# A change to a kernel

A Trainium2 kernel in Tile for eight cores. Each change is traced through the code before it is run; then its result is given, and at the end why.

## The inputs

From the reference program:

~~~python
kernel_name = 'mk_conv_preact_d2_conv_nchw256_746050'
~~~

The reference program's inputs, by name, type and shape, before any split over the cores:

~~~text
x: bfloat16 [8, 256, 128, 128]
L0_conv_Wp: bfloat16 [512, 256]
L0_conv_bp: bfloat16 [512]
L0_conv_Wm: bfloat16 [256, 256]
L0_conv_bm: bfloat16 [256]
L0_conv_alpha: bfloat16 [1]
L0_conv_beta: bfloat16 [1]
L1_conv_w1: bfloat16 [16, 256]
L1_conv_w2: bfloat16 [256, 16]
~~~

## The kernel

This version passes the check below. Parts that the changes do not touch are left out, as marked.

~~~python
import numpy as np
from concourse import mybir
import concourse.bass as bass
from concourse.libnrt import get_dma_mask_from_physical, PhysicalAddress, logical_to_physical_core_id
BF = mybir.dt.bfloat16
F32 = mybir.dt.float32
ACTF = mybir.ActivationFunctionType
ALU = mybir.AluOpType
# ... lines 9 to 15 stand in the diff
def _route(arm, rank):
    dst = logical_to_physical_core_id(arm.logical - arm.logical % 8 + rank, 0, trn_type="TRN2")
    pa = PhysicalAddress.from_phys(dst, node_id=arm.node_id_4)
    return pa, get_dma_mask_from_physical(arm.pa.phys, dst)
def _send(cc, arm, targets, src, sem):
    dsts = []
    for rank, ap in targets:
        pa, mask = _route(arm, rank)
        dsts.append(bass.Dst(ap, rid=pa.rid, pnc=pa.pnc, write_sem=sem.sem if hasattr(sem, "sem") else sem))
    cc.remote_dma_fused([bass.RemoteDMATransfer(dma_engine_mask=mask, src=src, dsts=dsts)])
def kernel(tc, ins, outs):
# ... lines 27 to 32 left out
    V, A, P, G = nc.vector, nc.scalar, nc.tensor, nc.gpsimd
    groups = [list(range(8))]
    pid = nc.sync.partition_id()
    is0 = nc.sync.snap(pid == 0)
    with ExitStack() as es:
        def pool(name, bufs):
            return es.enter_context(tc.sbuf_pool(name=name, bufs=bufs))
        def ppool(name, bufs):
# ... lines 41 to 48 stand in the diff
        oh_p = pool("oh", 5)
        land_p = pool("land", 3)
        w = pool("w", 2)
        u = pool("u", 1)
        sm = pool("sm", 2)
        ps_sim = ppool("ps_sim", 2)
        ps_bt = ppool("ps_bt", 2)
        ps_mm = ppool("ps_mm", 2)
# ... lines 57 to 59 left out
        eyeb_np = np.eye(128, dtype=np.float32)
        grp_np = np.kron(np.eye(16), np.ones((8, 8))).astype(np.float32)
        b32_np = np.kron(np.eye(4), np.ones((32, 32))).astype(np.float32)
        cmask_np = np.zeros((128, 2, 2), np.float32)
        for pch in range(128):
            cmask_np[pch, (pch // 32) // 2, (pch // 32) % 2] = 1
        par_np = np.zeros((128, 4), np.float32)
# ... lines 67 to 69 left out
        ex_np = np.zeros((128, 128), np.float32)
        ex_np[0:16] = grp_np[0:128:8]
        cst = np.concatenate([eyeb_np, grp_np, b32_np, cmask_np.reshape(128, 4), par_np, ex_np], axis=1)
        cst_sb = const.tile([128, 520], F32, name="cst_sb")
        nc.sync.dma_start(out=cst_sb[:], in_=nc.inline_tensor(cst, name="cst_all")[:, :])
        idf = cst_sb[:, 0:128]
        grp = cst_sb[:, 128:256]
        cmask = cst_sb[:, 384:388].rearrange("p (a b) -> p a b", a=2)
        exp16 = cst_sb[0:16, 392:520]
        par = cst_sb[:, 388:392]
        idb = const.tile([128, 128], BF, name="idb")
# ... lines 81 to 89 stand in the diff
        wmst = stg[:, 1, 0:512].rearrange("p (g c) -> p g c", g=2)
        nc.scalar.dma_start(out=wmst, in_=Wm.rearrange("(g p) c -> p g c", p=128))
        w1st = stg[0:16, 2, 0:256]
        nc.scalar.dma_start(out=w1st, in_=w1[:, :])
        w2st = stg[:, 3, 0:32].rearrange("p (g c) -> p g c", g=2)
        nc.scalar.dma_start(out=w2st, in_=w2.rearrange("(g p) c -> p g c", p=128))
        bst = const.tile([128, 2], BF, name="bst")
        nc.scalar.dma_start(out=bst[:], in_=bm.rearrange("(g p) -> p g", p=128))
        bpp_st = const.tile([128, 2], BF, name="bpp_st")
# ... lines 99 to 102 left out
        nc.scalar.dma_start(out=bpv_st, in_=bp.rearrange("(o d) -> o d", o=1).to_broadcast([128, 512]))
        ab_st = const.tile([128, 2], BF, name="ab_st")
        nc.scalar.dma_start(out=ab_st[:, 0:1], in_=alpha.rearrange("(o f) -> o f", o=1).to_broadcast([128, 1]))
        nc.scalar.dma_start(out=ab_st[:, 1:2], in_=beta.rearrange("(o f) -> o f", o=1).to_broadcast([128, 1]))
        bmc = const.tile([128, 2], F32, name="bmc")
        V.tensor_copy(out=bmc[:], in_=bst[:])
        bpp = const.tile([128, 2], F32, name="bpp")
        V.tensor_copy(out=bpp[:], in_=bpp_st[:])
        bpv = const.tile([128, 4, 32], F32, name="bpv")
        bpv5 = bpv_st.rearrange("p (g f t j) -> p g f t j", g=4, f=2, t=2)
        V.tensor_scalar(out=bpv[:], in0=bpv5[:, :, 0, 1, :], scalar1=par[:, 0:1], scalar2=None, op0=ALU.mult)
        V.scalar_tensor_tensor(out=bpv[:], in0=bpv5[:, :, 1, 1, :], scalar=par[:, 1:2], in1=bpv[:], op0=ALU.mult, op1=ALU.add)
        abf = const.tile([128, 2], F32, name="abf")
        V.tensor_copy(out=abf[:], in_=ab_st[:])
        WpT = const.tile([128, 2, 2, 8, 32], BF, name="WpT")
        for g in range(4):
            pt = ps_bt.tile([128, 4, 128], BF, name="bt_ps")
            for a in range(2):
                P.transpose(pt[:, a, :], wst[:, g, 128 * a:128 * a + 128], idb[:])
# ... lines 122 to 125 left out
        WmT = const.tile([128, 2, 256], BF, name="WmT")
        for a in range(2):
            pt = ps_bt.tile([128, 4, 128], BF, name="bt_ps")
            for g in range(2):
                P.transpose(pt[:, g, :], wmst[:, g, 128 * a:128 * a + 128], idb[:])
            V.tensor_copy(out=WmT[:, a, :], in_=pt[:, 0:2, :].rearrange("p g d -> p (g d)"))
        w1T = const.tile([128, 2, 16], F32, name="w1T")
        w2T = const.tile([16, 2, 128], F32, name="w2T")
        pt = ps_bt.tile([128, 4, 128], BF, name="bt_ps")
        for a in range(2):
            P.transpose(pt[:, a, 0:16], w1st[:, 128 * a:128 * a + 128], idb[0:16, 0:16])
            P.transpose(pt[0:16, 2 + a, :], w2st[:, a, :], idb[:])
        V.tensor_copy(out=w1T[:], in_=pt[:, 0:2, 0:16])
# ... lines 139 to 145 stand in the diff
        V.memset(lnk[:], 10 * float(np.log(2.0)))
        S = {}
        NPIX = 1.0 / (8 * 128 * 128)
        def group_stats(mean, src4, r_):
            V.tensor_scalar(out=mean, in0=src4[:, 0:2], scalar1=NPIX, scalar2=None, op0=ALU.mult)
            t2 = sm.tile([128, 2], F32, name="gs_t2")
            V.scalar_tensor_tensor(out=t2[:], in0=mean, scalar=-1.0, in1=mean, op0=ALU.mult, op1=ALU.mult)
            V.scalar_tensor_tensor(out=t2[:], in0=src4[:, 2:4], scalar=NPIX, in1=t2[:], op0=ALU.mult, op1=ALU.add)
            V.tensor_scalar(out=t2[:], in0=t2[:], scalar1=0.0, scalar2=1e-5, op0=ALU.max, op1=ALU.add)
            A.activation(t2[:], t2[:], ACTF.Ln)
            A.activation(r_, t2[:], ACTF.Exp, scale=-0.5)
        ev = {}
        def at(slot, phase, fn, *args):
# ... lines 159 to 207 stand in the diff
            for R in range(8):
# ... lines 209 to 219 stand in the diff
            P.matmul(pss[:, 0:4], lhsT=exp16, rhs=d["s4g"][:], start=True, stop=True)
            s4 = sm.tile([128, 4], F32, name="s4")
            V.tensor_copy(out=s4[:], in_=pss[:, 0:4])
            mean = sm.tile([128, 2], F32, name="mean1")
            rr = d["rr"] = sm.tile([128, 2], F32, name="rr1")
            group_stats(mean[:], s4[:], rr[:])
            mm = d["mm"] = sm.tile([128, 2, 2], BF, name="mm")
            V.tensor_copy(out=mm[:, 0, :], in_=mean[:])
            V.tensor_tensor(out=mm[:, 1, :], in0=mean[:], in1=mm[:, 0, :], op=ALU.subtract)
        def r3(n):
            d = S[n]
            Ws = d["Ws"] = w.tile([128, 2, 512], BF, name="Ws")
            for a in range(2):
                V.tensor_scalar(out=Ws[:, a, :], in0=WpT[:, a].rearrange("p t f j -> p (t f j)"), scalar1=d["rr"][:, a:a + 1], scalar2=None, op0=ALU.mult)
        def r4(n):
            d = S[n]
            Ws, mm, pb = d["Ws"], d["mm"], d["pb"]
            psb = ps_s.tile([128, 512], F32, name="small")
            for g in range(2):
                for a in range(2):
                    P.matmul(psb[:, 2 * g:2 * g + 2], lhsT=Ws[:, a, 128 * g:128 * g + 128], rhs=mm[:, :, a], start=(a == 0 and g == 0), stop=(a == 1), skip_group_check=True)
            for h in range(2):
                for a in range(2):
                    P.matmul(psb[:, 256:512], lhsT=mm[:, h, a:a + 1].to_broadcast([128, 128]), rhs=Ws[:, a, 256:512], start=False, stop=(h == 1 and a == 1), skip_group_check=True)
            bpc = d["bpc"] = sm.tile([128, 2], F32, name="bpc")
            pb2 = psb[:, 0:4].rearrange("p (g h) -> p g h", g=2)
            V.tensor_tensor(out=bpc[:], in0=bpp[:], in1=pb2[:, :, 0], op=ALU.subtract)
            V.tensor_tensor(out=bpc[:], in0=bpc[:], in1=pb2[:, :, 1], op=ALU.subtract)
            bsel = d["bsel"] = w.tile([128, 4, 32], F32, name="bsel")
            pv = psb[:, 256:512].rearrange("p (g f j) -> p g f j", g=4, f=2)
            V.scalar_tensor_tensor(out=bsel[:], in0=pv[:, :, 0, :], scalar=par[:, 2:3], in1=bpv[:], op0=ALU.mult, op1=ALU.add)
            V.scalar_tensor_tensor(out=bsel[:], in0=pv[:, :, 1, :], scalar=par[:, 3:4], in1=bsel[:], op0=ALU.mult, op1=ALU.add)
        def r5(n):
            d = S[n]
            Ws, bpc, pb = d["Ws"], d["bpc"], d["pb"]
# ... lines 255 to 318 stand in the diff
                    P.matmul(psq[:, 8 * q + 4 * g:8 * q + 4 * g + 4], lhsT=ysq[:, g, 128 * q:128 * q + 128], rhs=b32[:, 0:128:32], start=(q == 0 and g == 0), stop=True, skip_group_check=True)
            inv = d["inv", b] = sm.tile([128, 32], F32, name="inv")
            V.tensor_scalar(out=inv[:], in0=psq[:, 0:32], scalar1=1e-24, scalar2=float(2.0 ** 20), op0=ALU.max, op1=ALU.mult)
            A.activation(inv[:], inv[:], ACTF.Ln)
# ... lines 323 to 332 stand in the diff
            pq = d.pop(("sim", t))
            if t % 4 == 0:
                d["mx", t // 4] = sm.tile([128, 32], F32, name="mx")
            if t % 2 == 0:
                d["oh", t // 2] = oh_p.tile([128, 2, 512], BF, name="oh")
            mx, oh = d["mx", t // 4], d["oh", t // 2]
            j = 8 * (t % 4)
            V.tensor_reduce(out=mx[:, j:j + 8].rearrange("p (g f) -> p g f", f=2), in_=pq[:].rearrange("p (g s f) -> p g f s", g=4, f=2), axis=AX.X, op=ALU.max)
            mxb = mx[:, j:j + 8].rearrange("p (g o f) -> p g o f", g=4, o=1).to_broadcast([128, 4, 64, 2])
# ... lines 342 to 354 stand in the diff
            d = S[n]
            z = d["z", b] = sm.tile([128, 32], F32, name="z")
            V.tensor_tensor(out=z[:], in0=d.pop(("mx", b))[:], in1=d.pop(("inv", b))[:], op=ALU.mult)
            V.tensor_scalar(out=z[:], in0=z[:], scalar1=abf[:, 1:2], scalar2=-80.0, op0=ALU.add, op1=ALU.max)
            A.activation(z[:], z[:], ACTF.Exp, scale=-1.0)
        def z2(n, b):
            d = S[n]
            z = d.pop(("z", b))
            mv = d["mv", b] = sm.tile([128, 32], BF, name="mv")
            V.tensor_scalar(out=z[:], in0=z[:], scalar1=1.0, scalar2=None, op0=ALU.add)
            with nc.allow_low_precision("bf16 weights"):
                V.reciprocal(out=mv[:], in_=z[:])
        def mul(n, pr):
            d = S[n]
            mv = d["mv", pr // 2]
            t2 = pr % 2
            E_ = G if pr in POOLMUL else V
            mvb = mv[:, 16 * t2:16 * t2 + 16].rearrange("p (g o f) -> p g o f", g=8, o=1).to_broadcast([128, 8, 64, 2])
            ov = d["oh", pr][:].rearrange("p t (g s f) -> p (t g) s f", g=4, f=2)
# ... lines 374 to 381 stand in the diff
            if t % 4 == 0:
                d["BT", t // 4] = bt_p.tile([128, 4, 512], BF, name="BT")
            pag, pbt, oh, yv = d["pag"], d["pbt"], d["oh", pr], d["yv", pr]
# ... lines 385 to 493 stand in the diff
            for R in range(8):
                P.matmul(pss[:, 0:6], lhsT=d["every2"][:, R, :], rhs=idf[0:6, 0:6], start=(R == 0), stop=(R == 7))
            s6 = d["s6"] = sm.tile([128, 6], F32, name="s6")
            V.tensor_copy(out=s6[:], in_=pss[:, 0:6])
        def f2(n):
            d = S[n]
            s6 = d["s6"]
            psg = ps_s.tile([128, 512], F32, name="small")
            P.matmul(psg[:, 0:4], lhsT=grp, rhs=s6[:, 0:4], start=True, stop=True)
            mean = d["mean2"] = sm.tile([128, 2], F32, name="mean2")
            rr = d["rr2"] = sm.tile([128, 2], F32, name="rr2")
            group_stats(mean[:], psg, rr[:])
        def f3(n):
            d = S[n]
            s6, mean, rr = d["s6"], d["mean2"], d["rr2"]
            yc = sm.tile([128, 2], F32, name="yc")
            V.scalar_tensor_tensor(out=yc[:], in0=s6[:, 4:6], scalar=1.0 / 128, in1=mean[:], op0=ALU.mult, op1=ALU.subtract)
            V.tensor_tensor(out=yc[:], in0=yc[:], in1=rr[:], op=ALU.mult)
            psh = ps_s.tile([128, 512], F32, name="small")
            for a in range(2):
                P.matmul(psh[0:16, 0:1], lhsT=w1T[:, a, :], rhs=yc[:, a:a + 1], start=(a == 0), stop=(a == 1))
            h = d["h"] = sm.tile([16, 1], F32, name="h")
            V.tensor_scalar(out=h[:], in0=psh[0:16, 0:1], scalar1=0.0, scalar2=None, op0=ALU.max)
        def f4(n):
            d = S[n]
            psz = ps_s.tile([128, 512], F32, name="small")
            for a in range(2):
                P.matmul(psz[:, a:a + 1], lhsT=w2T[:, a, :], rhs=d["h"][:], start=(a == 0), stop=True, skip_group_check=True)
            sg = d["sg"] = sm.tile([128, 2], F32, name="sg")
            V.tensor_scalar(out=sg[:], in0=psz[:, 0:2], scalar1=-1.0, scalar2=80.0, op0=ALU.mult, op1=ALU.min)
            A.activation(sg[:], sg[:], ACTF.Exp)
        def f5(n):
            d = S[n]
            xt, sg, rr, mean = d["xt"], d["sg"], d["rr2"], d["mean2"]
            V.tensor_scalar(out=sg[:], in0=sg[:], scalar1=1.0, scalar2=None, op0=ALU.add)
            V.reciprocal(out=sg[:], in_=sg[:])
            V.tensor_tensor(out=sg[:], in0=sg[:], in1=rr[:], op=ALU.mult)
            Ac = sm.tile([128, 2], F32, name="Ac")
# ... lines 532 to 582 stand in the diff
                at(T + t - 1, 1, sim, n, t)
                at(T + t, 2, maxeq, n, t)
                at(T + 5 + t, 6, scat, n, t)
            for pr in range(8):
                at(T + 2 * pr + 2, 5, yval, n, pr)
                at(T + 4 * (pr // 2) + 4 + pr % 2, 5, mul, n, pr)
# ... lines 589 to 611 stand in the diff
                    fn(*args)
~~~

## The check

Each version is built for the chip and then run in the instruction-level simulator with its race detector on. The run must end, and the outputs must be finite and agree with the reference within bounds. A version can fail by a data race, a semaphore race, a deadlock, NaN or inf, wrong values, a read of memory that it has not written, or a refusal by the build. The simulator fills memory that was never written with NaN and refuses most reads of bytes that still belong to an earlier tile. Tile gives a tile its slot at its first write; tiles of one tag take their slots in the order in which the code first writes them, while other ready work may be reordered; a deadlock over slots is found when the kernel is built.

## Change 1, to the kernel above

~~~diff
--- before.py
+++ after.py
@@ -9,7 +9,7 @@
 AX = mybir.AxisListType
 NARM = 128
 def input_shard_spec():
-    return {"x": (None, None, ("core_a", "core_b", "hbm"), None)}
+    return {"x": (None, None, ("core_a", "core_b"), "hbm")}
 def _phys(arm, rank):
     tgt = arm.logical - arm.logical % 8 + rank
     return logical_to_physical_core_id(tgt, 0 if NARM == 128 else arm.logical // 128, trn_type="TRN2")
@@ -41,8 +41,8 @@
             return es.enter_context(tc.psum_pool(name=name, bufs=bufs))
         const = pool("const", 1)
         xp = pool("xp", 5)
+        ro_p = pool("ro", 2)
         yp_p = pool("yp", 2)
-        xf_p = pool("xf", 3)
         sq_p = pool("sq", 2)
         bt_p = pool("bt", 7)
         yv_p = pool("yv", 5)
@@ -81,9 +81,15 @@
         V.tensor_copy(out=idb[:], in_=idf)
         b32 = const.tile([128, 128], BF, name="b32")
         V.tensor_copy(out=b32[:], in_=cst_sb[:, 256:384])
-        dm = const.tile([128, 8], F32, name="dm")
-        eye8 = nc.inline_tensor(np.eye(8, dtype=np.float32), name="eye8")
-        nc.sync.dma_start(out=dm[:], in_=eye8[bass.ds(pid, 1), :].to_broadcast([128, 8]))
+        dm = const.tile([128, 2], F32, name="dm")
+        dg_np = np.zeros((8, 2), np.float32)
+        for r in range(8):
+            if r % 2 == r // 4:
+                dg_np[r, (r // 2) % 2] = 1
+        dgt = nc.inline_tensor(dg_np, name="dgt")
+        nc.sync.dma_start(out=dm[:], in_=dgt[bass.ds(pid, 1), :].to_broadcast([128, 2]))
+        pv_ = nc.vector.partition_id()
+        hb = nc.vector.snap(pv_ % 2)
         stg = land_p.tile([128, 7, 1024], BF, name="land")
         wst = stg[:, 0, 0:1024].rearrange("p (g c) -> p g c", g=4)
         nc.scalar.dma_start(out=wst, in_=Wp.rearrange("(g p) c -> p g c", p=128))
@@ -139,7 +145,7 @@
         V.tensor_copy(out=w2T[:], in_=pt[0:16, 2:4, :])
         Tbds = []
         for i in range(2):
-            tb = const.tile([128, 2, 4, 2, 32], BF, name=f"tbd{i}")
+            tb = const.tile([128, 4, 2, 32], BF, name=f"tbd{i}")
             G.memset(tb[:], 0.0)
             Tbds.append(tb)
         lnk = const.tile([128, 1], F32, name="lnk")
@@ -159,49 +165,37 @@
             ev.setdefault((slot, phase), []).append((fn, args))
         def load(n):
             d = S[n] = {}
-            xt = d["xt"] = xp.tile([128, 2, 2048], BF, name="xt")
-            for a in range(2):
-                nc.sync.dma_start(out=xt[:, a, :], in_=x[n, 128 * a:128 * a + 128].rearrange("p h w -> p (h w)"))
+            xt = d["xt"] = xp.tile([128, 2, 2, 1024], BF, name="xt")
+            for a in range(2):
+                nc.sync.dma_start(out=xt[:, :, a, :], in_=x[n, 128 * a:128 * a + 128].rearrange("p (k h) w -> p k (h w)", k=2))
+        def px(n, a, b, ln=512):
+            o = b * ln
+            return S[n]["xt"][:, o // 1024, a, o % 1024:o % 1024 + ln]
         def p_pool(n, a):
             d = S[n]
             xt = d["xt"]
             if a == 0:
                 d["own"] = w.tile([128, 64], F32, name="own")
                 d["st1"] = sm.tile([128, 4], F32, name="st1")
-            t1 = d["t1", a] = sq_p.tile([128, 2, 512], F32, name="v1a", tag="sq")
-            xa = xt[:, a, :].rearrange("p (h f) -> p h f", h=2)
-            G.tensor_tensor(out=t1[:], in0=xa[:, :, 0:512], in1=xa[:, :, 512:1024], op=ALU.add)
-            G.tensor_tensor(out=t1[:, :, 0:256], in0=t1[:, :, 0:256], in1=t1[:, :, 256:512], op=ALU.add)
+            t1 = d["t1", a] = sq_p.tile([128, 4, 256], F32, name="v1a", tag="sq")
+            for k in range(2):
+                xa = xt[:, k, a, :].rearrange("p (h f) -> p h f", h=2)
+                G.tensor_tensor(out=t1[:, 2 * k:2 * k + 2], in0=xa[:, :, 0:256], in1=xa[:, :, 256:512], op=ALU.add)
             G.tensor_tensor(out=t1[:, :, 0:128], in0=t1[:, :, 0:128], in1=t1[:, :, 128:256], op=ALU.add)
-            A.activation(junk[:], xt[:, a, :], ACTF.Square, accum_out=d["st1"][:, 2 + a:3 + a])
+            G.tensor_tensor(out=t1[:, :, 0:64], in0=t1[:, :, 0:64], in1=t1[:, :, 64:128], op=ALU.add)
+            A.activation(junk[:].rearrange("p (k f) -> p k f", k=2), xt[:, :, a, :], ACTF.Square, accum_out=d["st1"][:, 2 + a:3 + a])
         def p_red(n, a):
             d = S[n]
-            V.tensor_reduce(out=d["own"][:, 32 * a:32 * a + 32].rearrange("p (g b) -> p g b", g=2),
-                            in_=d.pop(("t1", a))[:, :, 0:128].rearrange("p g (b e) -> p g b e", e=8), axis=AX.X, op=ALU.add)
+            V.tensor_reduce(out=d["own"][:, 32 * a:32 * a + 32].rearrange("p (g b) -> p g b", g=4),
+                            in_=d.pop(("t1", a))[:, :, 0:64].rearrange("p g (b e) -> p g b e", e=8), axis=AX.X, op=ALU.add)
         def p_stat(n):
             d = S[n]
             own, st = d["own"], d["st1"]
             V.tensor_reduce(out=st[:, 0:2], in_=own[:].rearrange("p (a b) -> p a b", a=2), axis=AX.X, op=ALU.add)
             pss = ps_s.tile([128, 512], F32, name="small")
             P.matmul(pss[0:4, 0:16], lhsT=st[:], rhs=grp[:, 0:128:8], start=True, stop=True)
-            pay = sm.tile([4, 16], F32, name="pay1")
+            pay = d["pay1"] = sm.tile([4, 16], F32, name="pay1")
             V.tensor_copy(out=pay[:], in_=pss[0:4, 0:16])
-            every = d["every"] = u.tile([4, 8, 16], F32, name="every1")
-            pl = d["pl"] = u.tile([128, 4, 64], F32, name="pl")
-            with tc.collective(replica_groups=groups, shared_outs=[every[:], pl[:]], sems=2, stream="e1") as cc:
-                inc = cc.remote_dma_broadcast_einops(every[:], pay[:], remote_sem=cc.sems[0], repeat="R p f -> S p R f")
-                cc.wait_inc(cc.sems[0], inc, acquire=[every[:]])
-                for arm in tc.SwitchCoreId([mybir.EngineType.Pool], n=NARM):
-                    r = arm.logical % 8
-                    m = r % 4
-                    G.tensor_copy(out=pl[:, m, :], in_=own[:])
-                    _send(cc, arm, [(r ^ k, pl[:, m, :]) for k in range(1, 4)], own[:], cc.sems[1])
-                cc.wait_inc(cc.sems[1], 48, acquire=[pl[:]])
-        def xf_copy(n, fw):
-            d = S[n]
-            xf = d["xf", fw] = xf_p.tile([128, 2, 1024], BF, name="xf")
-            for a in range(2):
-                G.tensor_copy(out=xf[:, a, :].rearrange("p (r c) -> p r c", r=16), in_=d["xt"][:, a, :].rearrange("p (r w c) -> p w r c", r=16, w=2)[:, fw])
         def r1(n):
             d = S[n]
             pss = ps_s.tile([128, 512], F32, name="small")
@@ -209,11 +203,8 @@
                 P.matmul(pss[0:16, 0:4], lhsT=d["every"][:, R, :], rhs=idf[0:4, 0:4], start=(R == 0), stop=(R == 7))
             s4g = d["s4g"] = sm.tile([16, 4], F32, name="s4g")
             V.tensor_copy(out=s4g[:], in_=pss[0:16, 0:4])
-            pb = d["pb"] = u.tile([128, 2, 2, 64], BF, name="pb")
-            pl5 = d["pl"][:].rearrange("p m (a h f b) -> p a f m h b", a=2, h=2, f=2)
-            for a in range(2):
-                for f in range(2):
-                    V.tensor_scalar(out=pb[:, a, f, :].rearrange("p (m h b) -> p m h b", m=4, h=2), in0=pl5[:, a, f], scalar1=1.0 / 64, scalar2=None, op0=ALU.mult)
+            pb = d["pb"] = u.tile([128, 2, 64], BF, name="pb")
+            V.tensor_scalar(out=pb[:].rearrange("p a (m s) -> p a m s", m=2), in0=d["pl"][:].rearrange("p m (a s) -> p a m s", a=2), scalar1=1.0 / 64, scalar2=None, op0=ALU.mult)
         def r2(n):
             d = S[n]
             pss = ps_s.tile([128, 512], F32, name="small")
@@ -255,64 +246,60 @@
             psc = ps_s.tile([128, 512], F32, name="small")
             for g in range(2):
                 for a in range(2):
-                    P.matmul(psc[:, 128 * g:128 * g + 128], lhsT=Ws[:, a, 128 * g:128 * g + 128], rhs=pb[:, a].rearrange("p f s -> p (f s)"),
+                    P.matmul(psc[:, 64 * g:64 * g + 64], lhsT=Ws[:, a, 128 * g:128 * g + 128], rhs=pb[:, a],
                              start=(a == 0 and g == 0), stop=(a == 1), skip_group_check=True)
-            cp = d["cp"] = u.tile([128, 256], F32, name="cp")
-            csq = d["csq"] = u.tile([128, 256], BF, name="csq")
+            cp = d["cp"] = u.tile([128, 128], F32, name="cp")
+            csq = d["csq"] = u.tile([128, 128], BF, name="csq")
             for g in range(2):
-                A.activation(cp[:, 128 * g:128 * g + 128], psc[:, 128 * g:128 * g + 128], ACTF.Identity, bias=bpc[:, g:g + 1])
-                A.activation(csq[:, 128 * g:128 * g + 128], psc[:, 128 * g:128 * g + 128], ACTF.Square, bias=bpc[:, g:g + 1])
-            pbd = d["pbd"] = u.tile([128, 4, 64, 2], BF, name="pbd")
-            G.tensor_copy(out=pbd[:], in_=pb[:].rearrange("p a f (s o) -> p (a f) s o", o=1).to_broadcast([128, 4, 64, 2]))
+                A.activation(cp[:, 64 * g:64 * g + 64], psc[:, 64 * g:64 * g + 64], ACTF.Identity, bias=bpc[:, g:g + 1])
+                A.activation(csq[:, 64 * g:64 * g + 64], psc[:, 64 * g:64 * g + 64], ACTF.Square, bias=bpc[:, g:g + 1])
+            pbd = d["pbd"] = u.tile([128, 2, 64, 2], BF, name="pbd")
+            G.tensor_copy(out=pbd[:], in_=pb[:].rearrange("p a (s o) -> p a s o", o=1).to_broadcast([128, 2, 64, 2]))
         def r6(n):
             d = S[n]
             psn = ps_s.tile([128, 512], F32, name="small")
-            P.matmul(psn[:, 0:256], lhsT=b32[:], rhs=d["csq"][:], start=True, stop=True)
-            cn = d["cn"] = u.tile([128, 256], F32, name="cn")
-            V.tensor_scalar(out=cn[:], in0=psn[:, 0:256], scalar1=1e-24, scalar2=float(2.0 ** 20), op0=ALU.max, op1=ALU.mult)
+            P.matmul(psn[:, 0:128], lhsT=b32[:], rhs=d["csq"][:], start=True, stop=True)
+            cn = d["cn"] = u.tile([128, 128], F32, name="cn")
+            V.tensor_scalar(out=cn[:], in0=psn[:, 0:128], scalar1=1e-24, scalar2=float(2.0 ** 20), op0=ALU.max, op1=ALU.mult)
             A.activation(cn[:], cn[:], ACTF.Ln)
             A.activation(cn[:], cn[:], ACTF.Exp, scale=-0.5, bias=lnk[:])
         def r7(n):
             d = S[n]
             cn, cp = d["cn"], d["cp"]
             V.scalar_tensor_tensor(out=cn[:], in0=cn[:], scalar=abf[:, 0:1], in1=cp[:], op0=ALU.mult, op1=ALU.mult)
-            cbd = d["cbd"] = w.tile([128, 2, 2, 2, 64, 2], BF, name="cbd")
-            for f in range(2):
-                for g in range(2):
-                    src = cn[:, 128 * g + 64 * f:128 * g + 64 * f + 64]
-                    for fp in range(2):
-                        G.tensor_tensor(out=cbd[:, g, f, :, :, fp],
-                                        in0=src.rearrange("p (o s) -> p o s", o=1).to_broadcast([128, 2, 64]),
-                                        in1=cmask[:, :, fp:fp + 1].to_broadcast([128, 2, 64]), op=ALU.mult)
+            cbd = d["cbd"] = w.tile([128, 2, 2, 64, 2], BF, name="cbd")
+            for g in range(2):
+                for fp in range(2):
+                    G.tensor_tensor(out=cbd[:, g, :, :, fp],
+                                    in0=cn[:, 64 * g:64 * g + 64].rearrange("p (o s) -> p o s", o=1).to_broadcast([128, 2, 64]),
+                                    in1=cmask[:, :, fp:fp + 1].to_broadcast([128, 2, 64]), op=ALU.mult)
         def r8(n):
             d = S[n]
             pbd, Ws = d["pbd"], d["Ws"]
             psv = ps_s.tile([128, 512], F32, name="small")
-            for f in range(2):
-                for a in range(2):
-                    P.matmul(psv[:, 256 * f:256 * f + 256], lhsT=pbd[:, 2 * a + f].rearrange("p s o -> p (s o)"),
-                             rhs=Ws[:, a, 256:512], start=(a == 0 and f == 0), stop=(a == 1), skip_group_check=True)
-            cvs = d["cvs"] = w.tile([128, 8, 33], F32, name="cvs")
+            for a in range(2):
+                P.matmul(psv[:, 0:256], lhsT=pbd[:, a].rearrange("p s o -> p (s o)"), rhs=Ws[:, a, 256:512], start=(a == 0), stop=(a == 1))
+            cvs = d["cvs"] = w.tile([128, 4, 33], F32, name="cvs")
             G.memset(cvs[:, :, 32:33], 1.0)
-            pv4 = psv[:].rearrange("p (wg f j) -> p wg f j", wg=8, f=2)
+            pv4 = psv[:, 0:256].rearrange("p (g f j) -> p g f j", g=4, f=2)
             A.activation(cvs[:, :, 0:32], pv4[:, :, 0, :], ACTF.Copy, scale=par[:, 0:1])
             V.scalar_tensor_tensor(out=cvs[:, :, 0:32], in0=pv4[:, :, 1, :], scalar=par[:, 1:2], in1=cvs[:, :, 0:32], op0=ALU.mult, op1=ALU.add)
-        def yconv(n, fw, hh, g):
-            d = S[n]
-            if hh == 0 and g == 0:
-                d["yp", fw] = yp_p.tile([128, 2, 1024], BF, name="yp")
+        def yconv(n, b, g):
+            d = S[n]
+            if b % 2 == 0 and g == 0:
+                d["yp", b // 2] = yp_p.tile([128, 2, 1024], BF, name="yp")
             if g == 0:
-                d["ysq", fw, hh] = sq_p.tile([128, 2, 512], BF, name="ysq")
-            yp, ysq = d["yp", fw], d["ysq", fw, hh]
+                d["ysq", b] = sq_p.tile([128, 2, 512], BF, name="ysq")
+            yp, ysq = d["yp", b // 2], d["ysq", b]
             pm = ps_mm.tile([128, 512], F32, name="mm")
             for a in range(2):
-                P.matmul(pm[:], lhsT=d["Ws"][:, a, 128 * g:128 * g + 128], rhs=d["xf", fw][:, a, 512 * hh:512 * hh + 512], start=(a == 0), stop=(a == 1))
-            sl = slice(512 * hh, 512 * hh + 512)
+                P.matmul(pm[:], lhsT=d["Ws"][:, a, 128 * g:128 * g + 128], rhs=px(n, a, b), start=(a == 0), stop=(a == 1))
+            sl = slice(512 * (b % 2), 512 * (b % 2) + 512)
             A.activation(yp[:, g, sl], pm[:], ACTF.Identity, bias=d["bpc"][:, g:g + 1])
             G.tensor_tensor(out=ysq[:, g, :], in0=yp[:, g, sl], in1=yp[:, g, sl], op=ALU.mult)
         def norm(n, b):
             d = S[n]
-            ysq = d.pop(("ysq", b // 2, b % 2))
+            ysq = d.pop(("ysq", b))
             psq = ps_s.tile([128, 512], F32, name="small")
             for q in range(4):
                 for g in range(2):
@@ -323,10 +310,10 @@
             A.activation(inv[:], inv[:], ACTF.Exp, scale=-0.5, bias=lnk[:])
         def sim(n, t):
             d = S[n]
-            fw, q = t // 8, t % 8
+            q = t % 8
             pq = d["sim", t] = ps_sim.tile([128, 512], F32, name="sim")
             for g in range(2):
-                P.matmul(pq[:, 256 * g:256 * g + 256], lhsT=d["yp", fw][:, g, 128 * q:128 * q + 128], rhs=d["cbd"][:, g, fw].rearrange("p a s b -> p (a s b)"),
+                P.matmul(pq[:, 256 * g:256 * g + 256], lhsT=d["yp", t // 8][:, g, 128 * q:128 * q + 128], rhs=d["cbd"][:, g].rearrange("p a s b -> p (a s b)"),
                          start=(g == 0), stop=True, skip_group_check=True)
         def maxeq(n, t):
             d = S[n]
@@ -342,13 +329,12 @@
             V.tensor_tensor(out=oh[:, t % 2].rearrange("p (g s f) -> p g s f", g=4, f=2), in0=pq[:].rearrange("p (g s f) -> p g s f", g=4, f=2), in1=mxb, op=ALU.is_equal)
         def yval(n, pr):
             d = S[n]
-            fw, q = pr // 4, 2 * (pr % 4)
             yv = d["yv", pr] = yv_p.tile([128, 2, 8, 33], BF, name="yv")
             G.memset(yv[:, :, :, 32:33], 1.0)
             pm = ps_mm.tile([128, 512], F32, name="mm")
             for qq in range(2):
                 for a in range(2):
-                    P.matmul(pm[:, 256 * qq:256 * qq + 256], lhsT=d["xf", fw][:, a, 128 * (q + qq):128 * (q + qq + 1)], rhs=d["Ws"][:, a, 256:512],
+                    P.matmul(pm[:, 256 * qq:256 * qq + 256], lhsT=px(n, a, 2 * pr + qq, 128), rhs=d["Ws"][:, a, 256:512],
                              start=(qq == 0 and a == 0), stop=(a == 1), skip_group_check=True)
             A.copy(out=yv[:, :, :, 0:32].rearrange("p t f j -> p (t f) j"), in_=pm[:].rearrange("p (f j) -> p f j", j=32))
         def z1(n, b):
@@ -374,8 +360,8 @@
             E_.tensor_tensor(out=ov, in0=ov, in1=mvb, op=ALU.mult)
         def scat(n, t):
             d = S[n]
-            pr, fw, q = t // 2, t // 8, t % 8
-            if q == 0:
+            pr = t // 2
+            if t == 0:
                 d["pag"] = ps_ag.tile([128, 4, 66], F32, name="pag")
             if t % 2 == 0:
                 d["pbt"] = ps_bt.tile([128, 8, 128], BF, name="bt_ps")
@@ -385,109 +371,87 @@
             for g in range(4):
                 lw = oh[:, t % 2, 128 * g:128 * g + 128]
                 P.matmul(pag[:, g, :], lhsT=lw, rhs=yv[:, t % 2, 2 * g:2 * g + 2, :].rearrange("p f j -> p (f j)"),
-                         start=(q == 0 and g == 0), stop=(q == 7), skip_group_check=True)
+                         start=(t == 0 and g == 0), stop=(t == 15), skip_group_check=True)
                 P.transpose(pbt[:, 2 * g + t % 2, :], lw, idb[:])
             if t % 2 == 1:
                 d.pop(("oh", pr)), d.pop(("yv", pr))
                 BT = d["BT", t // 4]
                 A.copy(out=BT[:, :, 256 * (pr % 2):256 * (pr % 2) + 256], in_=pbt[:].rearrange("p (g t) l -> p g (t l)", g=4))
-            if q == 7:
-                if fw == 0:
-                    d["part"] = u.tile([128, 264], F32, name="part")
-                p4 = d["part"][:].rearrange("p (w g j) -> p w g j", w=2, g=4)
-                A.activation(p4[:, fw], pag[:, :, 0:33], ACTF.Copy, scale=par[:, 0:1])
-                V.scalar_tensor_tensor(out=p4[:, fw], in0=pag[:, :, 33:66], scalar=par[:, 1:2], in1=p4[:, fw], op0=ALU.mult, op1=ALU.add)
-        def sendE2(n):
-            d = S[n]
-            part = d["part"]
-            l2 = d["l2"] = u.tile([128, 3, 264], F32, name="l2")
-            with tc.collective(replica_groups=groups, shared_outs=[l2[:]], sems=1, stream="e2", alternate_barrier_sems=True) as cc:
-                for arm in tc.SwitchCoreId([mybir.EngineType.Pool], n=NARM):
-                    r = arm.logical % 8
-                    _send(cc, arm, [(r ^ k, l2[:, k - 1, :]) for k in range(1, 4)], part[:], cc.sems[0])
-                cc.wait_inc(cc.sems[0], 48, acquire=[l2[:]])
+            if t == 15:
+                part = d["part"] = u.tile([128, 4, 33], F32, name="part")
+                V.tensor_scalar(out=part[:], in0=pag[:, :, 0:33], scalar1=par[:, 0:1], scalar2=None, op0=ALU.mult)
+                V.scalar_tensor_tensor(out=part[:], in0=pag[:, :, 33:66], scalar=par[:, 1:2], in1=part[:], op0=ALU.mult, op1=ALU.add)
         def d1(n):
             d = S[n]
             part, l2, cvs = d["part"], d["l2"], d["cvs"]
-            tot = d["tot"] = u.tile([128, 8, 33], F32, name="tot")
-            tf = tot[:].rearrange("p g j -> p (g j)")
-            G.tensor_tensor(out=tf, in0=part[:], in1=cvs[:].rearrange("p w j -> p (w j)"), op=ALU.add)
-            for k in range(3):
-                G.tensor_tensor(out=tf, in0=tf, in1=l2[:, k, :], op=ALU.add)
-        def d2(n):
-            d = S[n]
-            tot, bsel = d["tot"], d["bsel"]
-            rc = sm.tile([128, 8], F32, name="rc")
+            tot = d["tot"] = u.tile([128, 4, 33], F32, name="tot")
+            V.tensor_tensor(out=tot[:], in0=part[:], in1=cvs[:], op=ALU.add)
+            V.tensor_tensor(out=tot[:], in0=tot[:], in1=l2[:], op=ALU.add)
+            rc = sm.tile([128, 4], F32, name="rc")
             V.reciprocal(out=rc[:], in_=tot[:, :, 32])
-            V.tensor_tensor(out=tot[:, :, 0:32], in0=tot[:, :, 0:32], in1=rc[:].rearrange("p (g o) -> p g o", o=1).to_broadcast([128, 8, 32]), op=ALU.mult)
+            V.tensor_tensor(out=tot[:, :, 0:32], in0=tot[:, :, 0:32], in1=rc[:].rearrange("p (g o) -> p g o", o=1).to_broadcast([128, 4, 32]), op=ALU.mult)
+            V.tensor_tensor(out=tot[:, :, 0:32], in0=tot[:, :, 0:32], in1=d["bsel"][:], op=ALU.add)
             tb = Tbds[n % 2]
-            t4 = tot[:].rearrange("p (w g) j -> p w g j", w=2)
-            for fw in range(2):
-                V.tensor_tensor(out=t4[:, fw, :, 0:32], in0=t4[:, fw, :, 0:32], in1=bsel[:], op=ALU.add)
             for f in range(2):
-                A.activation(tb[:].rearrange("p w g f j -> p (w g) f j")[:, :, f, :], tot[:, :, 0:32], ACTF.Copy, scale=par[:, f:f + 1])
+                A.activation(tb[:, :, f, :], tot[:, :, 0:32], ACTF.Copy, scale=par[:, f:f + 1])
         def d3(n):
             d = S[n]
             tb = Tbds[n % 2]
             ptt = ps_bt.tile([128, 8, 128], BF, name="bt_ps")
-            for i in range(4):
-                P.transpose(ptt[:, i, :], tb[:, i // 2, 2 * (i % 2):2 * (i % 2) + 2].rearrange("p g f j -> p (g f j)"), idb[:])
-            Tt = d["Tt"] = u.tile([128, 4, 128], BF, name="Tt")
-            A.copy(out=Tt[:], in_=ptt[:, 0:4, :])
+            for i in range(2):
+                P.transpose(ptt[:, i, :], tb[:, 2 * i:2 * i + 2].rearrange("p g f j -> p (g f j)"), idb[:])
+            Tt = d["Tt"] = u.tile([128, 2, 128], BF, name="Tt")
+            V.tensor_copy(out=Tt[:], in_=ptt[:, 0:2, :])
         def d4(n):
             d = S[n]
             Tt = d["Tt"]
-            Gs = d["Gs"] = u.tile([128, 2, 4, 256], BF, name="Gs")
+            Gs = d["Gs"] = u.tile([128, 4, 256], BF, name="Gs", tag="gs")
             for gg in range(2):
                 sl = slice(64 * gg, 64 * gg + 64)
-                for fw in range(2):
-                    pg = ps_mm.tile([128, 512], F32, name="mm")
-                    for g2 in range(2):
-                        P.matmul(pg[:, 256 * g2:256 * g2 + 256], lhsT=Tt[sl, 2 * fw + g2, :], rhs=WmT[sl, g2, :], start=(g2 == 0), stop=True, skip_group_check=True)
-                    A.copy(out=Gs[:, fw, gg::2, :], in_=pg[:].rearrange("p (g d) -> p g d", g=2))
+                pg = ps_mm.tile([128, 512], F32, name="mm")
+                for g2 in range(2):
+                    P.matmul(pg[:, 256 * g2:256 * g2 + 256], lhsT=Tt[sl, g2, :], rhs=WmT[sl, g2, :], start=(g2 == 0), stop=True, skip_group_check=True)
+                A.copy(out=Gs[:, gg::2, :], in_=pg[:].rearrange("p (g d) -> p g d", g=2))
         def dconv(n, c):
             d = S[n]
-            xt, Gs = d["xt"], d["Gs"]
+            Gs = d["Gs"]
             b, a = c // 2, c % 2
-            fw, hh = b // 2, b % 2
             if c == 0:
                 d["sa"] = sm.tile([128, 2, 4], F32, name="sa")
                 d["st2"] = sm.tile([128, 6], F32, name="st2")
-                d["trc"] = sm.tile([128, 2, 8], F32, name="trc")
-            x16 = xt[:].rearrange("p a (r c) -> p a r c", r=16)
-            xv = x16[:, a, 8 * hh:8 * hh + 8, 64 * fw:64 * fw + 64]
+                d["trc"] = sm.tile([128, 2, 2], F32, name="trc")
+            xv = px(n, a, b)
             BT = d["BT", b]
             pm = ps_mm.tile([128, 512], F32, name="mm")
             act = a == 1
             for g in range(4):
-                P.matmul(pm[:], lhsT=Gs[:, fw, g, 128 * a:128 * a + 128], rhs=BT[:, g, :], start=(g == 0), stop=(g == 3 and not act))
+                P.matmul(pm[:], lhsT=Gs[:, g, 128 * a:128 * a + 128], rhs=BT[:, g, :], start=(g == 0), stop=(g == 3 and not act))
             acc = d["sa"][:, a, b:b + 1]
             if act:
                 P.matmul(pm[:], lhsT=idb[:], rhs=xv, start=False, stop=True)
-                A.activation(xv, pm[:].rearrange("p (r c) -> p r c", r=8), ACTF.Identity, bias=bmc[:, a:a + 1], accum_out=acc)
+                A.activation(xv, pm[:], ACTF.Identity, bias=bmc[:, a:a + 1], accum_out=acc)
             else:
-                V.scalar_tensor_tensor(out=xv, in0=pm[:].rearrange("p (r c) -> p r c", r=8), scalar=bmc[:, a:a + 1], in1=xv, op0=ALU.add, op1=ALU.add, accum_out=acc)
+                V.scalar_tensor_tensor(out=xv, in0=pm[:], scalar=bmc[:, a:a + 1], in1=xv, op0=ALU.add, op1=ALU.add, accum_out=acc)
         def d5(n, a):
             d = S[n]
             xt, st, trc = d["xt"], d["st2"], d["trc"]
-            A.activation(junk[:], xt[:, a, :], ACTF.Square, accum_out=st[:, 2 + a:3 + a])
-            base = xt[:, a, :]
-            cand = bass.AP(tensor=base.tensor, offset=base.offset, ap=[base.ap[0], [16, 8], [129, 16]])
-            V.tensor_reduce(out=trc[:, a, :], in_=cand, axis=AX.X, op=ALU.add)
+            A.activation(junk[:].rearrange("p (k f) -> p k f", k=2), xt[:, :, a, :], ACTF.Square, accum_out=st[:, 2 + a:3 + a])
+            base = xt[:, 0, a, :]
+            tmp = sm.tile([128, 2, 2], F32, name="dtmp")
+            for k in range(2):
+                cand = bass.AP(tensor=base.tensor, offset=base.offset + 2048 * k + 16 * k, ap=[base.ap[0], [32, 2], [65, 16]])
+                V.tensor_reduce(out=tmp[:, k, :], in_=cand, axis=AX.X, op=ALU.add)
+            V.tensor_tensor(out=trc[:, a, :], in0=tmp[:, 0, :], in1=tmp[:, 1, :], op=ALU.add)
         def d6(n):
             d = S[n]
             st, trc = d["st2"], d["trc"]
             V.tensor_reduce(out=st[:, 0:2], in_=d["sa"][:], axis=AX.X, op=ALU.add)
-            V.tensor_tensor(out=trc[:], in0=trc[:], in1=dm[:].rearrange("p (o k) -> p o k", o=1).to_broadcast([128, 2, 8]), op=ALU.mult)
+            V.tensor_tensor(out=trc[:], in0=trc[:], in1=dm[:].rearrange("p (o k) -> p o k", o=1).to_broadcast([128, 2, 2]), op=ALU.mult)
             V.tensor_reduce(out=st[:, 4:6], in_=trc[:], axis=AX.X, op=ALU.add)
             pss = ps_s.tile([128, 512], F32, name="small")
             P.matmul(pss[0:6, 0:128], lhsT=st[:], rhs=idf, start=True, stop=True)
-            pay = u.tile([6, 128], F32, name="pay2")
+            pay = d["pay2"] = u.tile([6, 128], F32, name="pay2")
             V.tensor_copy(out=pay[:], in_=pss[0:6, 0:128])
-            every = d["every2"] = u.tile([6, 8, 128], F32, name="every2")
-            with tc.collective(replica_groups=groups, shared_outs=[every[:]], sems=1, stream="e3") as cc:
-                inc = cc.remote_dma_broadcast_einops(every[:], pay[:], remote_sem=cc.sems[0], repeat="R p f -> S p R f")
-                cc.wait_inc(cc.sems[0], inc, acquire=[every[:]])
         def f1(n):
             d = S[n]
             pss = ps_s.tile([128, 512], F32, name="small")
@@ -532,51 +496,120 @@
             V.tensor_scalar(out=Ac[:], in0=sg[:], scalar1=1.0, scalar2=None, op0=ALU.add)
             Bc = sm.tile([128, 2], F32, name="Bc")
             V.scalar_tensor_tensor(out=Bc[:], in0=sg[:], scalar=-1.0, in1=mean[:], op0=ALU.mult, op1=ALU.mult)
-            for a in range(2):
-                V.tensor_scalar(out=xt[:, a, :], in0=xt[:, a, :], scalar1=Ac[:, a:a + 1], scalar2=Bc[:, a:a + 1], op0=ALU.mult, op1=ALU.add)
-        def e4(n, j):
-            d = S[n]
-            xt = d["xt"]
-            a, h = j // 2, j % 2
-            land = land_p.tile([128, 7, 1024], BF, name="land")
-            hs = slice(1024 * h, 1024 * h + 1024)
-            with tc.collective(replica_groups=groups, shared_outs=[land[:]], sems=1, stream="e4", alternate_barrier_sems=True) as cc:
+            sx = d["sx"] = u.tile([128, 2, 1024], BF, name="sx")
+            ro = d["ro"] = ro_p.tile([128, 2, 16, 128], BF, name="ro")
+            xm = xt[:].rearrange("p k a f -> p (k a f)")
+            for a in range(2):
+                V.tensor_scalar(out=sx[:, a, :], in0=xm[:, bass.ds(2048 * (1 - hb) + 1024 * a, 1024)], scalar1=Ac[:, a:a + 1], scalar2=Bc[:, a:a + 1], op0=ALU.mult, op1=ALU.add)
+            for a in range(2):
+                V.tensor_scalar(out=ro[:, a, :, bass.ds(64 * hb, 64)], in0=xm[:, bass.ds(2048 * hb + 1024 * a, 1024)].rearrange("p (r c) -> p r c", c=64), scalar1=Ac[:, a:a + 1], scalar2=Bc[:, a:a + 1], op0=ALU.mult, op1=ALU.add)
+        def f6(n):
+            d = S[n]
+            V.tensor_copy(out=d["ro"][:].rearrange("p a r c -> p (a r) c")[:, :, bass.ds(64 * (1 - hb), 64)], in_=d["rx"][:].rearrange("p a (r c) -> p (a r) c", c=64))
+        blk = {}
+        def enter(B):
+            outs_, bid = [], 0
+            its = sorted(comms[B])
+            for kind, n, j in its:
+                d = S[n]
+                if kind == "E1":
+                    d["every"] = u.tile([4, 8, 16], F32, name="every1")
+                    d["pl"] = u.tile([128, 2, 64], F32, name="pl")
+                    outs_ += [d["every"][:], d["pl"][:]]
+                elif kind == "E2":
+                    d["l2"] = u.tile([128, 4, 33], F32, name="l2")
+                    outs_.append(d["l2"][:])
+                elif kind == "E3":
+                    d["every2"] = u.tile([6, 8, 128], F32, name="every2")
+                    outs_.append(d["every2"][:])
+                elif kind == "E5":
+                    d["rx"] = u.tile([128, 2, 1024], BF, name="rx")
+                    outs_.append(d["rx"][:])
+                else:
+                    d["land", j] = land_p.tile([128, 7, 1024], BF, name="land")
+                    outs_.append(d["land", j][:])
+            ns = len(its) + sum(k == "E1" for k, _, _ in its)
+            cm = tc.collective(replica_groups=groups, shared_outs=outs_, sems=ns, stream="s%d" % (B // 4 % 2), alternate_barrier_sems=True)
+            blk[B] = (cm, cm.__enter__(), its)
+        def body(B):
+            cm, cc, its = blk.pop(B)
+            si = iter(cc.sems)
+            sems = {it: [next(si) for _ in range(2 if it[0] == "E1" else 1)] for it in its}
+            for it in its:
+                kind, n, j = it
+                if kind in ("E1", "E3"):
+                    d = S[n]
+                    ev_, pay = (d["every"], d["pay1"]) if kind == "E1" else (d["every2"], d["pay2"])
+                    inc = cc.remote_dma_broadcast_einops(ev_[:], pay[:], remote_sem=sems[it][0], repeat="R p f -> S p R f")
+                    cc.wait_inc(sems[it][0], inc, acquire=[ev_[:]])
+            p2p = [it for it in its if it[0] != "E3"]
+            if p2p:
                 for arm in tc.SwitchCoreId([mybir.EngineType.Pool], n=NARM):
                     r = arm.logical % 8
+                    sent = False
+                    for it in p2p:
+                        kind, n, j = it
+                        d = S[n]
+                        sem = sems[it][-1]
+                        if kind == "E1":
+                            m = (r // 2) % 2
+                            G.tensor_copy(out=d["pl"][:, m, :], in_=d["own"][:])
+                            _send(cc, arm, [(r ^ 2, d["pl"][:, m, :])], d["own"][:], sem)
+                            sent = True
+                        elif kind == "E2":
+                            _send(cc, arm, [(r ^ 2, d["l2"][:])], d["part"][:], sem)
+                            sent = True
+                        elif kind == "E5":
+                            _send(cc, arm, [(r ^ 1, d["rx"][:])], d["sx"][:], sem)
+                            sent = True
+                        elif r != 0:
+                            src = d["ro"][:, j // 2].rearrange("p r c -> p (r c)")[:, 1024 * (j % 2):1024 * (j % 2) + 1024]
+                            _send(cc, arm, [(0, d["land", j][:, r - 1, :])], src, sem)
+                            sent = True
+                    if not sent:
+                        cc.wait_entry_barrier(synchronizes=[S[n]["land", j][:] for k, n, j in p2p])
                     if r == 0:
-                        cc.wait_entry_barrier(synchronizes=[land[:]])
-                        cc.wait_inc(cc.sems[0], 80, acquire=[land[:]])
-                    else:
-                        pa, mask = _route(arm, 0)
-                        cc.remote_dma(land[:, r - 1, :], xt[:, a, hs], remote_sem=cc.sems[0], pid=pa.pnc, routing_id=pa.rid, dma_engine_mask=mask)
-            o = out[n, 128 * a:128 * a + 128].rearrange("p (r f) w -> p r (f w)", r=16)
-            o = o.rearrange("p (r h) w -> p r h w", h=2) if False else out[n, 128 * a:128 * a + 128].rearrange("p (r h f) w -> p r h (f w)", r=8, h=2)
-            nc.sync.dma_start(out=o[:, 0, h, :], in_=xt[:, a, hs], cond=is0)
-            for r in range(1, 8):
-                nc.sync.dma_start(out=o[:, r, h, :], in_=land[:, r - 1, :], cond=is0)
-            if j == 3:
-                S.pop(n)
+                        for it in p2p:
+                            if it[0] == "E4":
+                                cc.wait_inc(sems[it][0], 80, acquire=[S[it[1]]["land", it[2]][:]])
+            for it in p2p:
+                d = S[it[1]]
+                if it[0] != "E4":
+                    cc.wait_inc(sems[it][-1], 16, acquire=[d[{"E1": "pl", "E2": "l2", "E5": "rx"}[it[0]]][:]])
+            cm.__exit__(None, None, None)
+            for kind, n, j in its:
+                if kind == "E4":
+                    d = S[n]
+                    a, h = j // 2, j % 2
+                    o = out[n, 128 * a:128 * a + 128].rearrange("p (r h f) w -> p r h (f w)", r=8, h=2)
+                    nc.sync.dma_start(out=o[:, 0, h, :], in_=d["ro"][:, a].rearrange("p r c -> p (r c)")[:, 1024 * h:1024 * h + 1024], cond=is0)
+                    for r in range(1, 8):
+                        nc.sync.dma_start(out=o[:, r, h, :], in_=d["land", j][:, r - 1, :], cond=is0)
+                    if j == 3:
+                        S.pop(n)
         junk = const.tile([128, 2048], BF, name="junk")
         POOLMUL = (1, 5)
+        comms = {}
+        def comm(B, *it):
+            comms.setdefault(B, []).append(it)
         for n in range(NI):
             T = 16 * n
-            at(max(T - 21, -21 - 2 + 2 * n) if n < 2 else T - 21, 9, load, n)
+            at(T - 20 if n >= 2 else -22 + n, 9, load, n)
             for a in range(2):
                 at(T - 18 + 2 * a, 3, p_pool, n, a)
-                at(T - 16 + 2 * a, 7, p_red, n, a)
-            at(T - 13, 7, p_stat, n)
+                at(T - 16 + 2 * a, 0, p_red, n, a)
+            at(T - 14, 0, p_stat, n)
+            comm(T - 14, "E1", n, 0)
             at(T - 10, 7, r1, n)
             at(T - 9, 7, r2, n)
-            at(T - 9, 8, xf_copy, n, 0)
             at(T - 8, 7, r3, n)
             at(T - 7, 7, r4, n)
             at(T - 6, 7, r5, n)
             at(T - 5, 7, r6, n)
             at(T - 4, 7, r7, n)
             at(T - 3, 7, r8, n)
-            at(T - 1, 8, xf_copy, n, 1)
             for c in range(8):
-                at(T - 6 + 2 * c, 3, yconv, n, c // 4, (c // 2) % 2, c % 2)
+                at(T - 6 + 2 * c, 3, yconv, n, c // 2, c % 2)
             for b, s_ in enumerate((-1, 3, 7, 11)):
                 at(T + s_, 4, norm, n, b)
             for t in range(16):
@@ -589,23 +622,28 @@
             for b in range(4):
                 at(T + 4 * b + 3, 5, z1, n, b)
                 at(T + 4 * b + 4, 0, z2, n, b)
-            at(T + 20, 8, sendE2, n)
-            at(T + 23, 8, d1, n)
-            at(T + 24, 8, d2, n)
-            at(T + 25, 7, d3, n)
-            at(T + 26, 7, d4, n)
+            comm(T + 22, "E2", n, 0)
+            at(T + 25, 0, d1, n)
+            at(T + 26, 7, d3, n)
+            at(T + 27, 7, d4, n)
             for c in range(8):
-                at(T + 27 + 2 * c, 3, dconv, n, c)
-            at(T + 40, 8, d5, n, 0)
-            at(T + 42, 3, d5, n, 1)
-            at(T + 42, 4, d6, n)
-            at(T + 44, 7, f1, n)
-            at(T + 45, 0, f2, n)
-            at(T + 45, 7, f3, n)
-            at(T + 46, 0, f4, n)
-            at(T + 46, 7, f5, n)
+                at(T + 28 + (0, 1, 3, 5, 7, 9, 11, 12)[c], 3, dconv, n, c)
+            at(T + 39, 8, d5, n, 0)
+            at(T + 41, 0, d5, n, 1)
+            at(T + 42, 0, d6, n)
+            comm(T + 42, "E3", n, 0)
+            at(T + 45, 7, f1, n)
+            at(T + 46, 0, f2, n)
+            at(T + 46, 7, f3, n)
+            at(T + 47, 0, f4, n)
+            at(T + 47, 7, f5, n)
+            comm(T + 50, "E5", n, 0)
+            at(T + 53, 7, f6, n)
             for j in range(4):
-                at(T + 47 + 3 * j, 8, e4, n, j)
+                comm(T + 54 + 4 * j, "E4", n, j)
+        for B in comms:
+            at(B - 2, 9, enter, B)
+            at(B, 9, body, B)
         with tc.manual_schedule():
             for key in sorted(ev):
                 for fn, args in ev[key]:
~~~

### Trace

1. Hunks in order.
 - Shard spec: H over `core_a, core_b`, W over `hbm`.
 - Pools: `xf` removed, `ro` (2 bufs) added.
 - `dm` becomes [128,2] from `dgt`; a vector register `hb` is added.
 - `Tbds` halves.
 - `load`, `px` and `p_pool` use `xt` as [128,k,a,1024], and `p_red` follows; E1 moves out of `p_stat`.
 - `r1`, `r5`–`r8`, `yconv`, `norm`, `sim`, `yval` lose the `fw` index.
 - `scat` makes one accumulation group per image, and `part` is [128,4,33].
 - `d1`–`d6` halve; `d5` has a new diagonal pattern.
 - `f5` writes `sx`/`ro`; `f6` is new.
 - `enter`/`body` hold all collectives on streams `s0`/`s1`.
 - The schedule slots move.

2. Does the shard match the peer arithmetic? The old row block of core r was 16r, in the order core_a, core_b, hbm. Now the row block is r//2 (32 rows) and the column half is r%2. A 64x64 region is shared by two cores that differ in bit 1, which is `r ^ 2`, with `m = (r // 2) % 2`. The halves across columns differ in bit 0, which is `r ^ 1`. These agree.

3. Pooling. For k=0, `xa` is [128,2,512], that is 8 rows of 64 each. Rows 0–3 plus 4–7 give 256, then 128, then 64. `p_red` sums runs of 8: 4 row blocks × 8 = 32 values per a. `own` is (a, 32) and `pl` is (m, a, 32). `r1` maps `p m (a s) -> p a m s`, so the centre index is 32m+s, the same on both peers. `v1a` is 4·256·4 = 4096 bytes, as before.

4. Does the diagonal hold? Core r has diagonal elements if r//4 equals r%2, starting at column 32·((r//2)%2), which is `dg_np`. The `cand` address is 2048k + 16k + 32c + 65i: row i of half k at column 32c+16k+i, as wanted. The largest is 1024+2048+16+32+975 = 4095, inside 4096 elements. Later dims stay in the partition, as the Trainium skill's SBUF page demands.

5. `px`: b=0 gives k=0, 0:512; b=3 gives k=1, 512:1024. With ln=128, index 15 gives k=1, 896:1024. `yconv`, `yval` and `dconv` all use this pixel order, so `BT` column blocks match `xv`.

6. PSUM groups. `pag` is opened at t=0, g=0 only and closed at t=15. By the PSUM page, `first_mm` clears the whole bank's bits once, then g=1..3 overwrite clear columns and later t accumulate. It is 1056 bytes, one bank. Evacuation is in `scat(n,15)` at T+20, and the next first write is at T+21. In `r5`, `psc` uses start only at g=0,a=0 with columns 64g; the a=1 matmuls add. `psv` has one group. `Tt` now comes through VectorE, a legal PSUM read.

7. Are slots freed in time, since order is manual?
 - `xt`: loaded T-20, last read `f5` T+47; the fifth successor loads T+60.
 - `yp`: yp0 read until T+6, reused T+10.
 - `BT`: block i is first written at 5+4i; b=0 is read to T+29 and reused T+33; b=3 is read to T+40 and reused T+45.
 - `Gs`: read to T+40, rewritten T+43.
 - `bsel`: read in `d1` at (T+25,0), rewritten by `r4(n+2)` at (T+25,7). Tight, but phase 0 precedes 7.
 - `cvs`: read T+25, rewritten T+29.
 - `ro`: T+47 to T+66, reused T+79.
 - `sx`: T+47 to T+50, reused T+63.
 - `trc`, `st2`: T+28 to T+42, reused T+60.

8. Order of producers. `p_red(n,1)` and `p_stat` share key (T-14,0); `at` inserts `p_red` first. `pay1` is written there and sent at (T-14,9). c=6 of `dconv` is at T+39 phase 3 and `d5(n,0)` at phase 8; c=7 is at T+40 and `d5(n,1)` at T+41; `d6` (T+42,0) precedes E3 at (T+42,9). `f6` at T+53 precedes E4 at T+54.

9. Column exchange. With hb=0, `sx` takes offset 2048 (rows 16–31), and `ro[..., 0:64]` takes rows 0–15. The peer (hb=1) sends offset 0, rows 0–15 of its columns, which `f6` puts at 64:128. Core r then owns rows 32(r//2)+16(r%2) = 16r, which is the row split of `out`. All of `ro` is written before E4. The vector slices use a register snapped on the vector engine.

10. Blocks. B mod 16: E1 2, E2 6, E3 10, E5 2, E4 6, 10, 14, 2. Each block enters at B-2 and exits at B, and blocks are at least 4 apart, so no two are open together. `B // 4 % 2`: 2→0, 6→1, 10→0, 14→1; -14→0. All cores take the same order, so there is no cross-core cycle from ordering. Landing buffers: `rx` is entered T+48, read T+53, entered again T+64; `pl` T-16, read T-10, again T; `l2` T+20, read T+25, again T+36; `every2` T+40, read T+45, again T+56.

11. Semaphore counts. One sender now feeds each of `pl`, `l2`, `rx`: 16 each, where three peers gave 48 before. E4 keeps 80 for seven senders, and `_send` replaces `cc.remote_dma`. Could the increment differ? In the passing code 80 over seven senders cannot be 16 each, so it depends on the route mask; three near senders at 16 and four far ones at 8 sum to 80. `_send` passes the same mask from `_route`. The old three-destination `_send` used only the last mask, that of r^3, and summed to 48, so r^3 counts 16. That the fused form counts far routes by the mask is not shown by a printed line; this stays a residue.

12. Does core 0 always pass the barrier? In an E4-only block `sent` is False for r=0 and `wait_entry_barrier` is called. At B≡10 core 0 has already broadcast E3, and then `sent` is False too, so it calls `wait_entry_barrier` after a broadcast. The old code had a broadcast followed by `_send` in one collective, so more than one use of the barrier existed; whether this pair is accepted is not printed. In E2+E4 and E1+E4+E5 blocks core 0 sends first. `cc.wait_inc` for land stands in the r=0 arm, before the shared waits; no send of the same block depends on them.

13. Space: `ro` 16384 + `sx` 4096 + `rx` 4096 bytes is gained; `xf` 12288, `l2` 2640, `cbd` 2048, `Gs` 2048, `Tbds` 1024, `cvs` 1056 and smaller halvings go, about 27 KB. The sum does not grow.

14. Weighing: geometry, lifetimes and order close. The riskiest new access is the dynamic half of `ro` filled from `rx`, closed by `cc.wait_inc(sems[it][-1], 16, acquire=...)` and the hb arithmetic of step 9. The residue is the E4 count under `_send` and the barrier call after a broadcast. The forecast is a pass.

Verdict before the run: it passes the check (chance of passing: 72 in 100).

### Result

The version passed the check.

## Why change 1 passed

A near version deadlocked:

~~~text
concourse.bass_interp.DeadlockException: Deadlock detected!
Tile bsel_2132 (needed by I-2133, InstTensorScalarPtr from kernel.py::241) is waiting for a slot of tag 'bsel' (without tag= or offset=, a tile's tag is its name) of pool 'w' (bufs=2); all of that tag's slots are held by bsel_1188, bsel_580.
If the tiles on a line above must be live at the same time, raise bufs= for their tag or give some of them another tag.
Core 0, ins I-2134, InstTensorScalarPtr from kernel.py::242 deadlocked waiting for instruction I-2133, InstTensorScalarPtr from kernel.py::241 to complete in instruction I-2134
[cut]
~~~

From that version to this one:

~~~diff
--- before.py
+++ after.py
@@ -624,5 +624,5 @@
                 at(T + 4 * b + 4, 0, z2, n, b)
             comm(T + 22, "E2", n, 0)
-            at(T + 25, 8, d1, n)
+            at(T + 25, 0, d1, n)
             at(T + 26, 7, d3, n)
             at(T + 27, 7, d4, n)
~~~

The tightest place is the `bsel` tag: pool `w` has two buffers, and with 16 slots per image, image n+2 comes 32 slots after n. `r4(n+2)` is placed at T+32-7 = (T+25, 7) and first writes its `bsel` there with `V.scalar_tensor_tensor(out=bsel[:], in0=pv[:, :, 0, :], ...)`. The last reader of image n's tile is in `d1`: `V.tensor_tensor(out=tot[:, :, 0:32], in0=tot[:, :, 0:32], in1=d["bsel"][:], op=ALU.add)`. The passing line `at(T + 25, 0, d1, n)` puts that read before phase 7 of the same slot. `sorted(ev)` under `tc.manual_schedule()` emits it first, so a slot can be freed.

The near version has `at(T + 25, 8, d1, n)`. The write comes first in code order, while the read that would free the slot follows it; both are VectorE instructions. The message names this: `bsel_2132` waits while `bsel_1188, bsel_580` hold both slots. That the oldest holder's reader is `d1` is read from the schedule; the message does not name it.

The rule that a tile of a full tag needs an earlier tile released comes from the message; the code supplies the order.

In the kernel before the change, `d2` read `bsel` at (T+24, 8), before (T+25, 7).

On a chip. No chip run of this version is shown, and a pass in the simulator leaves that open.

The trace in hindsight. The forecast was right. Step 7 decided it: "Tight, but phase 0 precedes 7" is the line on which the near version fails. Step 7 is off by one slot for `BT`: `scat` calls `tile()` at t % 4 == 0, but the first write is the `A.copy` at the next odd t, so block i is first written at 6+4i and the reuses fall at T+34 and T+46. In the same way `trc` and `st2` are first written in `d5`, at T+39, and next at T+71. Both slips are on the safe side.

Step 11 is right that "`_send` passes the same mask from `_route`", since an E4 send has one target. Its split of 80 is supported for the three near senders: the counts 48 in the code before and 16 in this one show 16 for each, which leaves 32 for the four far ones; that these count 8 each is not shown by a printed line. Its "where three peers gave 48 before" holds for `pl` and `l2` only, since `rx` is new. The pass settles that 80 agrees in the simulator, not how the far senders' 32 is composed.

Step 12 left open `wait_entry_barrier` after a broadcast; the pass settles that the builder and simulator accept it.

Step 13's "about 27 KB" is too high: the six items it lists sum to 21104 bytes, and the smaller halvings in the diff add a little over 4 KB, so about 25 KB go. That still exceeds the 24576 bytes gained, so its conclusion that the sum does not grow holds.

To carry over. When a software-pipelined schedule under manual order is moved, compare for each tag with few buffers the (slot, phase) of the last use of a tile with the first write of the tile that comes bufs tiles later in that tag (image n+bufs where the tag has one tile per image), down to the phase within one slot.
